# A change to a kernel

A Trainium2 kernel in raw Bass. Each change is traced through the code before it is run; then its result is given, and at the end why.

## The inputs

The reference program's inputs, by name, type and shape:

~~~text
x: float32 [1, 256, 512]
ctx_1024: float32 [1, 25088, 512]
L0_xattn_Wq: float32 [128, 512]
L0_xattn_bq: float32 [128]
L0_xattn_Wk: float32 [128, 512]
L0_xattn_bk: float32 [128]
L0_xattn_Wv: float32 [512, 512]
L0_xattn_bv: float32 [512]
L0_attn_W_kv_down: float32 [512, 128]
L0_attn_W_k_up: float32 [128, 512]
L0_attn_W_v_up: float32 [128, 512]
L0_attn_W_q: float32 [512, 512]
L0_attn_W_q_rope: float32 [512, 32]
L0_attn_W_k_rope: float32 [128, 32]
L0_attn_W_o: float32 [512, 512]
L0_ffn_gate_w: float32 [8, 512]
L0_ffn_wg: float32 [8, 512, 128]
L0_ffn_wu: float32 [8, 512, 128]
L0_ffn_wd: float32 [8, 128, 512]
~~~

## The kernel

This version passes the check below. Parts that the changes do not touch are left out, as marked.

~~~python
from contextlib import ExitStack
import concourse.bass as bass
from concourse import mybir
ALU = mybir.AluOpType
ACT = mybir.ActivationFunctionType
F32 = mybir.dt.float32
F32R = mybir.dt.float32r
BF16 = mybir.dt.bfloat16
U32 = mybir.dt.uint32
AX_X = mybir.AxisListType.X
P = 128
T = 256
D = 512
TILE = 2048
EPS = 1e-5
SC = 1.0 / float(P) ** 0.5
HALF = (slice(0, TILE // 2), slice(TILE // 2, TILE))
UNITS = [(0, list(range(8))), (1, list(range(4))), (0, list(range(8, 16)))] + \
    [(1, list(range(4 * k, 4 * k + 4))) for k in range(1, 4)]
NU = len(UNITS)
class Steps:
    def __init__(self, sem, names, inc=1):
        self.sem, self.names, self.inc, self.done = sem, list(names), inc, 0
        self.value = {n: inc * (i + 1) for i, n in enumerate(self.names)}
        assert len(self.value) == len(self.names)
    def of(self, name):
        return self.sem, self.value[name]
    def mark(self, name):
        assert self.names[self.done] == name, (self.names[self.done], name)
        self.done += 1
        return self.sem, self.inc
class Named:
    pass
def half(r):
    return slice(r * P, r * P + P)
def flat(t):
    return t.rearrange("p a b -> p (a b)")
def signals(nc, ctx, NB):
    def steps(name, names, inc=1):
        return Steps(ctx.enter_context(nc.semaphore("s_" + name)), names, inc)
    s = Named()
    tiles, last = range(NB), NB - 1
# ... lines 43 to 73 left out
    s.zh, s.zl, s.za = (steps(n, tiles) for n in ("zh", "zl", "za"))
    s.av, s.avh = (steps(n, range(NB - 2)) for n in ("av", "avh"))
    s.uph, s.upl = (steps(n, range(10)) for n in ("uph", "upl"))
    s.wqh, s.wql, s.woh, s.wol = (steps(n, range(2)) for n in ("wqh", "wql", "woh", "wol"))
    s.zs, s.zs1, s.zr = (steps(n, ["z"]) for n in ("zs", "zs1", "zr"))
    s.xb = steps("xb", range(2))
    s.av0, s.av1 = steps("av0", ["y"]), steps("av1", ["y"])
    s.ya = steps("ya", [0, (1, 0), (1, 1)])
    s.yt, s.yt_e, s.yt_l, s.xp = (steps(n, range(2)) for n in ("yt", "yt_e", "yt_l", "xp"))
    s.x1 = steps("x1", range(4))
    s.cs = steps("cs", range(2))
    s.hqh, s.hql, s.ck, s.ckv, s.qr, s.kr, s.k, s.v, s.ve = (
        steps(n, range(2)) for n in ("hqh", "hql", "ck", "ckv", "qr", "kr", "k", "v", "ve"))
    s.ka = steps("ka", [(0, 0), (0, 1), (0, 2), (0, 3), (1, 0), (1, 1), (1, 2), (1, 3)])
    s.rt = steps("rt", [(r, k) for r in range(2) for k in range(3)])
# ... lines 89 to 108 left out
def program(nc, x, ctxn, ctxt, wkt, wqt, wvt, bqk, bv, kvd, kup, vup, wq, qrope, krope, wo, gate, wg, wu, wd,
            cossin, ident, mask, iota, out):
    NB = ctxn.shape[0] // D
    last = NB - 1
    with ExitStack() as ctx:
        s = signals(nc, ctx, NB)
        def sb(name, shape, dt=F32):
            return ctx.enter_context(nc.sbuf_tensor(name, shape, dt))
        def several(name, n, shape, dt=F32):
            with ExitStack() as group:
                return [group.enter_context(nc.sbuf_tensor(f"{name}{i}", shape, dt)) for i in range(n)]
        def once(name, shape, dt=F32):
            with nc.sbuf_tensor(name, shape, dt) as t:
                return t
        ps = [ctx.enter_context(nc.psum_tensor(f"ps{i}", [P, 1024], F32)) for i in range(4)]
        def bank(i):
            return ps[i // 2][:, 512 * (i % 2):512 * (i % 2) + 512]
        bqk_s = sb("bqk_s", [P, 2])
        id_s = sb("id_s", [P, P])
        x_s = sb("x_s", [P, 2, D])
        h_s = sb("h_s", [P, 2, D])
        yTh = once("yTh", [P, 4, T], F32R)
# ... lines 131 to 133 left out
        yTl = once("yTl", [P, 4, T], F32R)
# ... lines 135 to 143 left out
        wvh = sb("wvh", [P, 4, D], F32R)
        aT, _ = several("aT", 2, [P, 4, T])
        aTl, aTh = several("aTs", 2, [P, 4, T], F32R)
        wvl = sb("wvl", [P, 4, D], F32R)
# ... lines 148 to 168 left out
        def sm(name, shape, dt=F32):
            return stream.enter_context(nc.sbuf_tensor(name, shape, dt))
# ... lines 171 to 177 left out
        wql = sm("wql", [P, 4, D], F32R)
# ... lines 179 to 190 left out
        wqh = once("wqh", [P, 4, D], F32R)
# ... lines 192 to 198 left out
        _, hqh, hql = several("hq", 3, [P, 4, T], F32R)
# ... lines 200 to 203 left out
        def sa(name, shape, dt=F32):
            return att.enter_context(nc.sbuf_tensor(name, shape, dt))
# ... lines 206 to 210 left out
        rt = rtx.enter_context(nc.sbuf_tensor("rt", [32, 3, 2, T], F32))
        cs2 = rtx.enter_context(nc.sbuf_tensor("cs2", [64, 2, T], F32))
# ... lines 213 to 223 left out
        x1, y_s = x_s, h_s
# ... lines 225 to 232 left out
        SB, TB = ((4, 6), (5, 7)), (0, 3)
        UB, IB = ((5, 7), (4, 0)), (3, 6)
        SIDES = ((2, slice(0, T)), (5, slice(T, D)))
        def stat(k, n=2):
            return st[:, k:k + n]
        def col(m, k, n=1):
            return st[:, 32 * (m % 2) + k:32 * (m % 2) + k + n]
        def raw_t(b):
            return raw1 if b == 1 else rawt
        def raw_n(b, k):
            return wst if (b, k) == (1, 1) else rawn[:, HALF[k]]
        def t_landed(b, k):
            return (s.dtb if b == 1 else s.dt)[k]
        def n_landed(b, k):
            return s.dn0 if k == 0 else s.dn1b if b == 1 else s.dn1
        def n_part(parts, spare, b, k):
            return spare[:, HALF[1]] if (b, k) == (last, 1) else parts[(2 * b + k) % 3][:]
        def up_turn(b):
            i = (b - 17) // 2
            return i if b >= 17 and b % 2 == 1 and i < len(ups) else None
        def chunks(bk):
            return bank(bk).rearrange("p (c n) -> p c n", c=4)
        def sbank(p, u):
            return bank(SB[p % 2][u])
        def weights_t(p, u):
            return (s.wta if (p, u) in s.wta.value else s.wtv).of((p, u))
        block = ctx.enter_context(nc.Block())
        @block.sync
        def _(e):
            def load_t(b, k):
                e.dma_start(raw_t(b)[:, HALF[k]], ctxt[b][:, HALF[k]]).then_inc(*t_landed(b, k).mark(b))
            def load_n(b, k):
                e.dma_start(raw_n(b, k), ctn[b][:, HALF[k]]).then_inc(*n_landed(b, k).mark(b))
            def t_split(b, k):
                e.wait_ge(*s.th.of((b, k)))
                e.wait_ge(*s.tl.of((b, k)))
            def n_split(b, k):
                e.wait_ge(*s.nh.of((b, k)))
                e.wait_ge(*s.nl.of((b, k)))
# ... lines 272 to 308 left out
                    e.dma_start(wq_s[:], wq).then_inc(*s.dwq2.mark("w"))
            n_split(last, 1)
            e.dma_start(wo_s[:], wo).then_inc(*s.dwo.mark("w"))
            wdp = [flat(wd[:, 2 * k:2 * k + 2, :]) for k in range(4)]
            e.wait_ge(*s.kp.of(last))
            e.dma_start(wds[0][:], wdp[0]).then_inc(*s.dwd[0].mark(0))
            e.wait_ge(*s.av1.of("y"))
            e.dma_start(wds[1][:], wdp[1]).then_inc(*s.dwd[1].mark(1))
            for k in range(2):
                e.wait_ge(*s.wdl.of(k))
                e.dma_start(wds[k][:], wdp[k + 2]).then_inc(*s.dwd[k].mark(k + 2))
            for i, (r, cols) in enumerate(((0, slice(0, D)), (1, SIDES[0][1]), (1, SIDES[1][1]))):
                e.wait_ge(*s.o.of(i))
                e.dma_start(outr[:, r, cols], o_s[:, r, cols]).then_inc(*s.dout.mark(i))
            e.wait_ge(*s.dout.of(2))
        @block.gpsimd
        def _(e):
            e.memset(wz[:], 0.0).then_inc(*s.wz.mark("wz"))
            e.memset(zacc[:], 0.0).then_inc(*s.pz.mark("zacc"))
            e.memset(one_s[:], 1.0).then_inc(*s.pz.mark("one"))
        @block.scalar
        def _(e):
            def copy(dst, src, scale=1.0):
                return e.activation(dst, src, ACT.Copy, scale=scale)
            def table(fn, c=1):
                return e.activation(sq[0:1, c:c + 1], sq[0:1, 0:1], fn)
            def split_t(b, k):
                e.wait_ge(*t_landed(b, k).of(b))
                if b == 1:
                    e.wait_ge(*s.kw.of(k))
                    e.wait_ge(*s.tl.of((0, k)))
                copy(th[:, HALF[k]], raw_t(b)[:, HALF[k]]).then_inc(*s.th.mark((b, k)))
            def split_n(b, k):
                e.wait_ge(*n_landed(b, k).of(b))
                if k == 0 and b >= 2:
                    e.wait_ge(*s.av.of(b - 2))
                if k == 1 and 1 <= b < last:
                    e.wait_ge(*s.avh.of(b - 1))
                copy(n_part(nh, th, b, k), raw_n(b, k)).then_inc(*s.nh.mark((b, k)))
            def key_part(b):
                e.wait_ge(*s.kp.of(b))
                e.activation(kph[:], bank(b % 2), ACT.Identity, bias=bqk_s[:, 1:2]).then_inc(*s.kph.mark(b))
            def weights(b):
                for g in range(2):
                    e.wait_ge(*s.s.of((b, g)))
                    if b and g == 0:
                        e.wait_ge(*s.zl.of(b - 1))
                        e.wait_ge(*s.za.of(b - 1))
                    gs = slice(512 * g, 512 * g + 512)
                    e.activation(zf[:, gs], bank(2 + g), ACT.Sigmoid, scale=SC).then_inc(*s.zf.mark((b, g)))
                e.wait_ge(*s.zf.of((b, 1)))
                copy(zh[b % 2][:], zf[:]).then_inc(*s.zh.mark(b))
            def query_weights(k):
                if k == 0:
                    e.wait_ge(*s.dwq2.of("w"))
                e.wait_ge(*s.th.of((last, k)))
                e.wait_ge(*s.tl.of((last, k)))
                n = slice(2 * k, 2 * k + 2)
                copy(flat(wqh[:, n]), flat(wq_s[:, n]), -0.125).then_inc(*s.wqh.mark(k))
            e.dma_start(wk_s[:], wkt).then_inc(*s.dwk.mark("w"))
            e.dma_start(id_s[:], ident).then_inc(*s.did.mark("w"))
            e.dma_start(bqk_s[:], bqk).then_inc(*s.dbk.mark("w"))
            e.wait_ge(*s.sq0.of("sq"))
# ... lines 372 to 380 left out
            e.wait_ge(*s.lnt.of(("first", 0)))
            copy(hT[:, :, 0:P], chunks(6), 2.0).then_inc(*s.lne_a.mark("first"))
            split_n(0, 0)
            split_t(1, 0)
# ... lines 385 to 402 left out
                    query_weights(0)
                i = up_turn(b)
                if i is not None:
                    e.wait_ge(*s.dup.of(i))
                    copy(ups[i][1], wst).then_inc(*s.uph.mark(i))
            weights(last)
            def sum_turned(r, bk):
                e.wait_ge(*s.yt.of(r))
                copy(yTh[:, :, half(r)], chunks(bk)).then_inc(*s.yt_e.mark(r))
            def output_weights(k):
                n = slice(2 * k, 2 * k + 2)
                copy(flat(woh[:, n]), flat(wo_s[:, n])).then_inc(*s.woh.mark(k))
            def root(m):
                e.wait_ge(*s.ln.of(("aggr", m)))
                e.activation(col(m, 14), col(m, 9), ACT.Sqrt, bias=eps_s[:]).then_inc(*s.lnq.mark(m))
            def key_copies(r, bk, part):
                src = bank(bk).rearrange("p (t n) -> p t n", t=4)
                for i in part:
                    copy(ka[64 * (i % 2):64 * (i % 2) + 32, i // 2::2, half(r)],
                         src[32 * i:32 * i + 32]).then_inc(*s.ka.mark((r, i)))
            def value_copy(r, bk):
                e.wait_ge(*s.v.of(r))
                copy(v_s[:, r, :], bank(bk)).then_inc(*s.ve.mark(r))
            def latent(r, bk):
                e.wait_ge(*s.ck.of(r))
                copy(ckv[:, half(r)], bank(bk)[:, 0:P]).then_inc(*s.ckv.mark(r))
            def query_copies(t, bk):
                e.wait_ge(*s.q.of(t))
                for i in (0, 2):
                    copy(qa[64 * (i % 2):64 * (i % 2) + 32, 2 * t + i // 2, :],
                         bank(bk)[32 * i:32 * i + 32, 0:T]).then_inc(*s.qaa.mark((t, i)))
            table(ACT.Sqrt)
            e.wait_ge(*s.av0.of("y"))
            copy(y_s[:, 0, :], bank(4)).then_inc(*s.ya.mark(0))
            sum_turned(0, 6)
            e.wait_ge(*s.dwo.of("w"))
            output_weights(0)
            root(0)
            e.wait_ge(*s.av1.of("y"))
            for w, cols in enumerate((slice(0, T), slice(T, D))):
                copy(y_s[:, 1, cols], bank(5)[:, cols]).then_inc(*s.ya.mark((1, w)))
            sum_turned(1, 7)
            output_weights(1)
            e.wait_ge(*s.dlate.of(9))
            for w, f in enumerate((-0.125, 1.0)):
                copy(cs2[:, w, :], cs_s[:], f).then_inc(*s.cs.mark(w))
            e.wait_ge(*s.lne_v.of(0))
            copy(hqh[:, :, half(0)], hT[:, :, half(0)]).then_inc(*s.hqh.mark(0))
            latent(0, 1)
            root(1)
            e.wait_ge(*s.lnt.of((1, 3)))
            copy(hT[:, 2:4, half(1)], chunks(7)[:, 2:4], 2.0).then_inc(*s.lne_a.mark(1))
            e.wait_ge(*s.lne_v.of(1))
            e.wait_ge(*s.lne_a.of(1))
            copy(hqh[:, :, half(1)], hT[:, :, half(1)]).then_inc(*s.hqh.mark(1))
            e.wait_ge(*s.k.of(0))
            key_copies(0, 4, range(1))
# ... lines 460 to 482 left out
            def weights_out(p, u):
                e.wait_ge(*s.tr.of((p, u)))
                if p >= 2:
                    e.wait_ge(*s.pv.of(p - 2))
                copy(wT[2 * (p % 2) + u][:], bank(TB[u])).then_inc(*s.wta.mark((p, u)))
# ... lines 488 to 508 left out
            def norm_high(r, bk):
                e.wait_ge(*s.lnt.of(2 + r))
                copy(hTh[:, :, half(r)], chunks(bk), 2.0).then_inc(*s.lneh.mark(r))
            def norm_full(r, bk):
                e.wait_ge(*s.lnel.of(r))
                copy(hT[:, :, half(r)], chunks(bk), 2.0).then_inc(*s.lne_a.mark(2 + r))
            def down_high(k):
                e.wait_ge(*s.dwd[k % 2].of(k))
                copy(flat(wdh[:, 2 * k:2 * k + 2]), wds[k % 2][:]).then_inc(*s.wdh.mark(k))
            def square(r, k):
                e.wait_ge(*s.gm.of((r, k)))
                if r:
                    e.wait_ge(*s.it.of((r - 1, k)))
                e.activation(g2[k][:], gm[k][:], ACT.Square).then_inc(*s.g2.mark((r, k)))
            def turned(r, k):
                e.wait_ge(*s.ti.of((r, k)))
                if r:
                    e.wait_ge(*s.wd.of((r - 1, k)))
                copy(ith[k][:], bank(IB[k])).then_inc(*s.ith.mark((r, k)))
# ... lines 528 to 546 left out
        def _(e):
            def split_t(b, k):
                n = HALF[k]
                e.wait_ge(*t_landed(b, k).of(b))
                e.wait_ge(*s.th.of((b, k)))
                if b == 1:
                    e.wait_ge(*(s.kl.of("kl") if k == 0 else s.kp.of(0)))
                e.tensor_tensor(tl[:, n], raw_t(b)[:, n], th[:, n], ALU.subtract).then_inc(*s.tl.mark((b, k)))
            def split_n(b, k):
                e.wait_ge(*n_landed(b, k).of(b))
                e.wait_ge(*s.nh.of((b, k)))
                if k == 0 and b >= 2:
                    e.wait_ge(*s.av.of(b - 2))
                if k == 1 and 1 <= b < last:
                    e.wait_ge(*s.avh.of(b - 1))
                if (b, k) == (last, 1):
                    e.wait_ge(*s.kp.of(last))
                e.tensor_tensor(n_part(nl, tl, b, k), raw_n(b, k), n_part(nh, th, b, k),
                                ALU.subtract).then_inc(*s.nl.mark((b, k)))
            def key_part(b):
                e.wait_ge(*s.kph.of(b))
                e.scalar_tensor_tensor(out=kpl[:], in0=bank(b % 2), scalar=bqk_s[:, 1:2], in1=kph[:],
                                       op0=ALU.add, op1=ALU.subtract).then_inc(*s.kpl.mark(b))
            def weights(b):
                e.wait_ge(*s.zh.of(b))
                e.tensor_tensor(zl[b % 2][:], zf[:], zh[b % 2][:], ALU.subtract).then_inc(*s.zl.mark(b))
            def weight_sum(b):
                e.wait_ge(*s.zf.of((b, 1)))
                e.wait_ge(*(s.za.of(b - 1) if b else s.pz.of("zacc")))
                e.tensor_tensor(zacc[:], zacc[:], zf[:], ALU.add).then_inc(*s.za.mark(b))
            def query_weights(k):
                n = slice(2 * k, 2 * k + 2)
                e.wait_ge(*s.wqh.of(k))
                e.scalar_tensor_tensor(out=flat(wql[:, n]), in0=flat(wq_s[:, n]), scalar=-0.125, in1=flat(wqh[:, n]),
                                       op0=ALU.mult, op1=ALU.subtract).then_inc(*s.wql.mark(k))
            e.memset(eps_s[:], EPS).then_inc(*s.eps.mark("eps"))
            e.memset(sq[:], 1.0).then_inc(*s.sq0.mark("sq"))
# ... lines 584 to 599 left out
            for r in range(2):
                e.tensor_scalar(h_s[:, r, :], x_s[:, r, :], mv[:, r, 0:1], stat(26 + r, 1),
                                ALU.subtract, ALU.mult).then_inc(*s.lnh.mark(("first", r)))
            e.wait_ge(*s.wkh.of("w"))
            e.tensor_tensor(wkl[:], wk_s[:], wkh[:], ALU.subtract).then_inc(*s.wkl.mark("w"))
            split_t(0, 0)
            e.wait_ge(*s.lnt.of(("first", 1)))
            e.tensor_scalar(hT[:, :, P:T], chunks(7), 2.0, None, ALU.mult).then_inc(*s.lne_v.mark("first"))
            split_t(0, 1)
            split_n(0, 0)
            e.wait_ge(*s.qph.of("q"))
            e.scalar_tensor_tensor(out=qpl[:], in0=bank(6)[:, 0:T], scalar=bqk_s[:, 0:1], in1=qph[:],
                                   op0=ALU.add, op1=ALU.subtract).then_inc(*s.qpl.mark("q"))
            key_part(0)
            split_t(1, 0)
            split_t(1, 1)
            for b in range(NB - 1):
# ... lines 617 to 629 left out
                if i is not None:
                    e.wait_ge(*s.uph.of(i))
                    e.tensor_tensor(ups[i][2], wst, ups[i][1], ALU.subtract).then_inc(*s.upl.mark(i))
            weights(last)
            weight_sum(last)
            e.wait_ge(*s.za.of(last))
            e.tensor_reduce(zsum[:], zacc[:].rearrange("p (j n) -> p n j", j=4), AX_X, ALU.add).then_inc(*s.zs.mark("z"))
            def sum_turned(r, bk):
                e.wait_ge(*s.yt_e.of(r))
                if r == 0:
                    e.wait_ge(*s.zs.of("z"))
                e.tensor_tensor(yTl[:, :, half(r)], chunks(bk), yTh[:, :, half(r)],
                                ALU.subtract).then_inc(*s.yt_l.mark(r))
            def output_weights(k):
                n = slice(2 * k, 2 * k + 2)
                e.wait_ge(*s.woh.of(k))
                e.tensor_tensor(flat(wol[:, n]), flat(wo_s[:, n]), flat(woh[:, n]), ALU.subtract).then_inc(*s.wol.mark(k))
            def norm_stats(m, bk):
                r = m % 2
                e.tensor_tensor(x1[:, r, :], bank(bk), x1[:, r, :], ALU.add).then_inc(*s.x1.mark(m))
                e.wait_ge(*s.x1.of(m))
                e.bn_stats(col(m, 0, 6), x1[:, r, :]).then_inc(*s.ln.mark(("stats", m)))
                e.wait_ge(*s.ln.of(("stats", m)))
                e.bn_aggr(col(m, 8, 2), col(m, 0, 6)).then_inc(*s.ln.mark(("aggr", m)))
                e.wait_ge(*s.ln.of(("aggr", m)))
                e.tensor_scalar(col(m, 12), col(m, 9), EPS, None, ALU.add).then_inc(*s.ln.mark(("eps", m)))
            def norm_rows(m):
                r = m % 2
                e.wait_ge(*s.lnq.of(m))
                e.reciprocal(col(m, 16), col(m, 14)).then_inc(*s.ln.mark(("rec", m)))
                e.wait_ge(*s.ln.of(("rec", m)))
                e.scalar_tensor_tensor(out=col(m, 18), in0=col(m, 12), scalar=col(m, 16), in1=col(m, 14),
                                       op0=ALU.mult, op1=ALU.add).then_inc(*s.ln.mark(("add", m)))
                e.wait_ge(*s.ln.of(("add", m)))
                e.reciprocal(col(m, 20), col(m, 18)).then_inc(*s.ln.mark(("inv", m)))
                e.wait_ge(*s.ln.of(("inv", m)))
                e.tensor_scalar(h_s[:, r, :], x1[:, r, :], col(m, 8), col(m, 20),
                                ALU.subtract, ALU.mult).then_inc(*s.lnh.mark(m))
            def query_low(r):
                e.wait_ge(*s.hqh.of(r))
                e.tensor_tensor(hql[:, :, half(r)], hT[:, :, half(r)], hqh[:, :, half(r)],
                                ALU.subtract).then_inc(*s.hql.mark(r))
            def rope(r, bk):
                n = half(r)
                e.wait_ge(*s.kr.of(r))
                if r == 0:
                    e.wait_ge(*s.cs.of(1))
                for k in range(2):
                    a = bank(bk)[32 * k:32 * k + 32, 0:T].rearrange("p (w n) -> p w n", w=2)
                    e.tensor_tensor(rt[:, k, :, n], a, cs2[32 * k:32 * k + 32, :, n],
                                    ALU.mult).then_inc(*s.rt.mark((r, k)))
                e.wait_ge(*s.rt.of((r, 1)))
                e.tensor_tensor(rt[:, 2, :, n], rt[:, 0, :, n], rt[:, 1, :, n], ALU.add).then_inc(*s.rt.mark((r, 2)))
            def spread(r, u):
                n = half(r)
                if u == 0:
                    e.wait_ge(*s.rt.of((r, 2)))
                d = qk[64 * u + 32:64 * u + 64, :, n].rearrange("p (w s) n -> p w s n", w=2)
                a = rt[:, 2, :, n].rearrange("p w (o n) -> p w o n", o=1).to_broadcast([32, 2, 8, P])
                e.tensor_copy(d, a).then_inc(*s.ro.mark((r, u)))
            def query_copies(t, bk):
                e.wait_ge(*s.q.of(t))
                for i in (1, 3):
                    e.tensor_copy(qa[64 * (i % 2):64 * (i % 2) + 32, 2 * t + i // 2, :],
                                  bank(bk)[32 * i:32 * i + 32, 0:T]).then_inc(*s.qav.mark((t, i)))
            sum_turned(0, 6)
            e.wait_ge(*s.zs1.of("z"))
            e.tensor_copy(zcol[:], bank(0)[:, 0:2]).then_inc(*s.zr.mark("z"))
            e.wait_ge(*s.zr.of("z"))
            e.wait_ge(*s.dlate.of(9))
            for r in range(2):
                e.scalar_tensor_tensor(out=x_s[:, r, :], in0=bv_s[:], scalar=zcol[:, r:r + 1], in1=x_s[:, r, :],
                                       op0=ALU.mult, op1=ALU.add).then_inc(*s.xb.mark(r))
            output_weights(0)
            e.wait_ge(*s.xp.of(0))
            e.wait_ge(*s.xb.of(1))
            norm_stats(0, 2)
            norm_rows(0)
            sum_turned(1, 7)
            e.wait_ge(*s.lnt.of(0))
            e.tensor_scalar(hT[:, :, half(0)], chunks(0), 2.0, None, ALU.mult).then_inc(*s.lne_v.mark(0))
            output_weights(1)
            query_low(0)
            e.wait_ge(*s.xp.of(1))
            norm_stats(1, 3)
            norm_rows(1)
            e.wait_ge(*s.lnt.of((1, 1)))
            e.tensor_scalar(hT[:, 0:2, half(1)], chunks(0)[:, 0:2], 2.0, None, ALU.mult).then_inc(*s.lne_v.mark(1))
            rope(0, 2)
            query_low(1)
# ... lines 720 to 726 left out
            def maxima(p):
                c = 4 // (UNITS[p][0] + 1)
                for u in range(2):
                    e.wait_ge(*s.ss.of((p, u)))
                    e.tensor_reduce(sm_s[:, 2 * p + u, 4:4 + c], sbank(p, u).rearrange("p (c n) -> p c n", c=c),
                                    AX_X, ALU.min).then_inc(*s.mx.mark((p, u)))
            def weights_out(p, u):
                e.wait_ge(*s.tr.of((p, u)))
                if p in (2, 3):
                    e.wait_ge(*s.pv.of(p - 2))
                e.tensor_copy(wT[2 * (p % 2) + u][:], bank(TB[u])).then_inc(*s.wtv.mark((p, u)))
            def sums(qt):
                p = max(p for p in range(NU) if UNITS[p][0] == qt)
                e.wait_ge(*s.ex.of((p, 1, 3 if qt == 0 else 1)))
                e.reciprocal(einv[:, qt, :], esum[:, qt, :]).then_inc(*s.rc.mark(("inv", qt)))
                e.wait_ge(*s.rc.of(("inv", qt)))
                e.tensor_copy(eexp, einv[:, qt, :].rearrange("p (h o) -> p h o", o=1).to_broadcast([P, 16, 32])
                              ).then_inc(*s.rc.mark(("wide", qt)))
            src = [bank(1 + qt).rearrange("p (t n) -> p t n", t=4) for qt in range(2)]
            r4 = rr[:].rearrange("p (t n) -> p t n", t=4)
            def out_high(qt):
                e.wait_ge(*s.rrs.of(qt))
                e.wait_ge(*s.pv.of(2 if qt == 0 else 5))
                e.tensor_tensor(aTh[:, :, half(qt)], src[qt], r4, ALU.mult).then_inc(*s.ah.mark(qt))
            def out_low(qt):
                n = half(qt)
                e.tensor_tensor(aT[:, :, n], src[qt], r4, ALU.mult).then_inc(*s.ae.mark(qt))
                e.wait_ge(*s.ae.of(qt))
                e.tensor_tensor(aTl[:, :, n], aT[:, :, n], aTh[:, :, n], ALU.subtract).then_inc(*s.al.mark(qt))
            maxima(0)
            query_copies(2, 2)
# ... lines 758 to 778 left out
            def norm_low(r, bk):
                n = half(r)
                e.wait_ge(*s.lneh.of(r))
                e.scalar_tensor_tensor(out=hTl[:, :, n], in0=chunks(bk), scalar=2.0, in1=hTh[:, :, n],
                                       op0=ALU.mult, op1=ALU.subtract).then_inc(*s.lnel.mark(r))
            def down_low(k):
                n = slice(2 * k, 2 * k + 2)
                e.wait_ge(*s.wdh.of(k))
                e.tensor_tensor(flat(wdl[:, n]), wds[k % 2][:], flat(wdh[:, n]), ALU.subtract).then_inc(*s.wdl.mark(k))
            def route(r, bk):
                e.wait_ge(*s.lg.of(r))
                e.tensor_copy(lg[:, r, :], bank(bk)[:, 0:8]).then_inc(*s.gt.mark(("copy", r)))
                e.wait_ge(*s.gt.of(("copy", r)))
                e.max(mx[:, r, :], lg[:, r, :]).then_inc(*s.gt.mark(("max", r)))
                e.wait_ge(*s.gt.of(("max", r)))
                e.max_index(ix[:, r, :], mx[:, r, :], lg[:, r, :]).then_inc(*s.gt.mark(("index", r)))
                e.wait_ge(*s.gt.of(("index", r)))
                e.tensor_copy(ixf[:, r:r + 1], ix[:, r, 0:1]).then_inc(*s.gt.mark(("float", r)))
                e.wait_ge(*s.gt.of(("float", r)))
                e.tensor_scalar(oh[:, r, :], io_s[:], ixf[:, r:r + 1], None, ALU.is_equal).then_inc(*s.gt.mark(("hot", r)))
            def square(r, k):
                hot = oh[:, r, 4 * k:4 * k + 4].rearrange("p (e o) -> p e o", o=1).to_broadcast([P, 4, P])
                e.wait_ge(*s.gu.of((r, k, 0)))
                if k == 0:
                    e.wait_ge(*s.gt.of(("hot", r)))
                if r:
                    e.wait_ge(*s.it.of((r - 1, k)))
                e.scalar_tensor_tensor(out=gm[k][:].rearrange("p (e n) -> p e n", e=4),
                                       in0=bank(UB[k][0]).rearrange("p (e n) -> p e n", e=4), scalar=0.0, in1=hot,
                                       op0=ALU.max, op1=ALU.mult).then_inc(*s.gm.mark((r, k)))
            def inter(r, k):
                e.wait_ge(*s.g2.of((r, k)))
                e.wait_ge(*s.gu.of((r, k, 1)))
                if r:
                    e.wait_ge(*s.ti.of((r - 1, k)))
                e.tensor_tensor(it[k][:], bank(UB[k][1]), g2[k][:], ALU.mult).then_inc(*s.it.mark((r, k)))
            def turned(r, k):
                e.wait_ge(*s.ith.of((r, k)))
                e.tensor_tensor(itl[k][:], bank(IB[k]), ith[k][:], ALU.subtract).then_inc(*s.itl.mark((r, k)))
            def result(i, r, step, b, cols):
                e.wait_ge(*s.wd.of(step))
                e.tensor_tensor(o_s[:, r, cols], b, x1[:, r, cols], ALU.add).then_inc(*s.o.mark(i))
            norm_low(0, 6)
            e.wait_ge(*s.wo.of(1))
# ... lines 823 to 848 left out
        def _(e):
            def mm(o, w, x, start, stop):
                return e.matmul(o, w, x, start=start, stop=stop)
            KEYS = [(wkh, th), (wkl, th), (wkh, tl)]
            def key(b, i, c):
                w, t = KEYS[i]
                return mm(bank(b % 2), w[:, c * P:(c + 1) * P], t[:, c * 512:(c + 1) * 512],
                          (i, c) == (0, 0), (i, c) == (2, 3))
            def keys(b):
                for i in range(3):
                    for c in range(4):
                        if c % 2 == 0 and i != 1:
                            e.wait_ge(*(s.th if i == 0 else s.tl).of((b, c // 2)))
                        m = key(b, i, c)
                m.then_inc(*s.kp.mark(b))
            def score(b, i, j):
                k, w = [(kph, qph), (kph, qpl), (kpl, qph)][i]
                return mm(bank(2 + j // 2)[:, T * (j % 2):T * (j % 2) + T], k[:, j * P:(j + 1) * P], w[:],
                          i == 0 and j % 2 == 0, i == 2 and j % 2 == 1)
            def scores(b):
                e.wait_ge(*s.kph.of(b))
                e.wait_ge(*s.zf.of((b - 1, 1)))
                for j in range(4):
                    for i in range(3):
                        if (i, j) == (2, 0):
                            e.wait_ge(*s.kpl.of(b))
                        m = score(b, i, j)
                    if j % 2:
                        m.then_inc(*s.s.mark((b, j // 2)))
            def value(b, j, r, i):
                z, parts, spare = [(zh, nh, th), (zl, nh, th), (zh, nl, tl)][i]
                n = n_part(parts, spare, b, j // 2)[:, (j % 2) * D:(j % 2) * D + D]
                return mm(bank(4 + r), z[b % 2][:, j * T + r * P:j * T + r * P + P], n,
                          (b, i, j) == (0, 0, 0), (b, i, j) == (last, 2, 3))
            def value_waits(b, k, i):
                if i == 0:
                    if k == 0:
                        e.wait_ge(*s.zh.of(b))
                    e.wait_ge(*s.nh.of((b, k)))
                elif i == 2:
                    e.wait_ge(*s.nl.of((b, k)))
                elif k == 0:
                    e.wait_ge(*s.zl.of(b))
            def values(b):
                for i in (0, 2, 1):
                    value_waits(b, 0, i)
                    for j in range(2 if b == 0 else 1):
                        for r in range(2):
# ... lines 897 to 902 left out
                for j in (2, 3):
                    for r in range(2):
                        for i in range(3):
                            if (j, r, i) in ((2, 0, 0), (2, 0, 2)):
                                value_waits(b, 1, i)
                            m = value(b, j, r, i)
                m.then_inc(*s.av.mark(b))
            def row_values(b, r, js, waits):
                for i in (0, 2, 1):
                    if waits:
                        value_waits(b, 0, i)
                    for j in (0, 1):
                        value(b, j, r, i)
                for j in js:
                    for i in range(3):
                        if waits and j == 2 and i != 1:
                            value_waits(b, 1, i)
                        m = value(b, j, r, i)
                return m
            def transposes(src, r, bk):
                for k in range(4):
                    m = e.transpose(bank(bk)[:, k * P:(k + 1) * P], src[:, r, k * P:(k + 1) * P], id_s[:])
                return m
            e.wait_ge(*s.wz.of("wz"))
# ... lines 927 to 959 left out
            for i in range(3):
                if i:
                    e.wait_ge(*(s.qpl.of("q") if i == 1 else s.kpl.of(0)))
                for j in range(4):
                    m = score(0, i, j)
# ... lines 965 to 978 left out
                keys(b + 1)
                if b < NB - 2:
                    values(b)
            row_values(last - 1, 0, (2, 3), True)
            scores(last)
            row_values(last - 1, 1, (2,), False)
            row_values(last, 0, (2, 3), True).then_inc(*s.av0.mark("y"))
            for i in range(3):
                value(last - 1, 3, 1, i)
            def project_v(r, bk):
                e.wait_ge(*s.yt_e.of(r))
                for i, (t, w) in enumerate(((yTh, wvh), (yTh, wvl), (yTl, wvh))):
                    if i == 2:
                        e.wait_ge(*s.yt_l.of(r))
                    for c in range(4):
                        m = mm(bank(bk), t[:, c, half(r)], w[:, c, :], (i, c) == (0, 0), (i, c) == (2, 3))
                m.then_inc(*s.xp.mark(r))
            def project(o, w, n):
                for c in range(4):
                    m = mm(o, w[:, c, :], hT[:, c, n], c == 0, c == 3)
                return m
            def latents(r, b_c, b_q, b_k, b_v):
                n = half(r)
                project(bank(b_c)[:, 0:P], kvd_s, n).then_inc(*s.ck.mark(r))
                e.wait_ge(*s.x1.of(r))
                project(bank(b_q)[:, 0:P], qr_s, n).then_inc(*s.qr.mark(r))
                e.wait_ge(*s.ckv.of(r))
                mm(bank(b_q)[:, P:T], kr_s[:], ckv[:, n], True, True).then_inc(*s.kr.mark(r))
                for t in range(4):
                    m = mm(bank(b_k)[:, P * t:P * t + P], kup_s[:, P * t:P * t + P], ckv[:, n], t == 0, t == 3)
                m.then_inc(*s.k.mark(r))
                values_up(r, b_v, 0)
            def values_up(r, b_v, k):
                w = slice(T * k, T * k + T)
                return mm(bank(b_v)[:, w], ckv[:, half(r)], vup_s[:, w], k == 0, k == 1)
            def query(t, bk):
                n = half(t)
                for i, (w, h) in enumerate(((wqh, hqh), (wql, hqh), (wqh, hql))):
                    if t == 0:
                        for step in ((s.hqh, s.wqh), (s.wql,), (s.hql,))[i]:
                            e.wait_ge(*step.of(1))
                    for c in range(4):
                        m = mm(bank(bk)[:, 0:T], w[:, c, n], h[:, c, :], (i, c) == (0, 0), (i, c) == (2, 3))
                m.then_inc(*s.q.mark(t))
            e.wait_ge(*s.ya.of(0))
            transposes(y_s, 0, 6).then_inc(*s.yt.mark(0))
            for i in (0, 2, 1):
                value(last, 0, 1, i)
            e.wait_ge(*s.zs.of("z"))
            e.wait_ge(*s.pz.of("one"))
            for r in range(2):
                m = mm(bank(0)[:, r:r + 1], zsum[:, half(r)], one_s[:], True, True)
            m.then_inc(*s.zs1.mark("z"))
            e.wait_ge(*s.upl.of(1))
            e.wait_ge(*s.zf.of((last, 1)))
            project_v(0, 2)
            for j in (1, 2, 3):
                for i in range(3):
                    m = value(last, j, 1, i)
            m.then_inc(*s.av1.mark("y"))
            for k in range(4):
                if k % 2 == 0:
                    e.wait_ge(*s.ya.of((1, k // 2)))
                m = e.transpose(bank(7)[:, k * P:(k + 1) * P], y_s[:, 1, k * P:(k + 1) * P], id_s[:])
            m.then_inc(*s.yt.mark(1))
            e.wait_ge(*s.lnh.of(0))
            e.wait_ge(*s.zr.of("z"))
            transposes(h_s, 0, 0).then_inc(*s.lnt.mark(0))
            project_v(1, 3)
            e.wait_ge(*s.lne_v.of(0))
            latents(0, 1, 2, 4, 6)
            e.wait_ge(*s.lnh.of(1))
            for k in range(4):
                e.transpose(bank(0 if k < 2 else 7)[:, k * P:(k + 1) * P], h_s[:, 1, k * P:(k + 1) * P],
                            id_s[:]).then_inc(*s.lnt.mark((1, k)))
            values_up(0, 6, 1).then_inc(*s.v.mark(0))
            e.wait_ge(*s.lne_v.of(1))
            e.wait_ge(*s.lne_a.of(1))
            latents(1, 5, 7, 3, 0)
            values_up(1, 0, 1).then_inc(*s.v.mark(1))
            query(0, 1)
            query(1, 5)
            e.wait_ge(*s.rt.of((0, 2)))
            query(2, 2)
            def head_scores(p):
                qt, heads = UNITS[p]
                n = P * (qt + 1)
                for i, h in enumerate(heads):
                    u, k = h % 2, i // 2
                    rows = slice(64 * u, 64 * u + 64)
                    mm(sbank(p, u)[:, n * k:n * k + n], qa[rows, h // 2, half(qt)], ka[rows, h // 2, 0:n],
                       i < 2, False)
                c = 512 // n
                for u in range(2):
                    o = sbank(p, u).rearrange("p (c n) -> p c n", c=c)[:, :, n - P:n]
                    mm(o, mk_s[:, 1, :], mk_s[:, 0:1, :].to_broadcast([P, c, P]), False, True).then_inc(*s.ss.mark((p, u)))
            def weights_turn(p):
                for u in range(2):
                    e.wait_ge(*s.ex.of((p, u, 4 // (UNITS[p][0] + 1) - 1)))
                    if p:
                        e.wait_ge(*weights_t(p - 1, u))
                    for c in range(4):
                        m = e.transpose(bank(TB[u])[:, c * P:c * P + P], w_s[2 * (p % 2) + u][:, c * P:c * P + P], id_s[:])
                    m.then_inc(*s.tr.mark((p, u)))
            def head_values(p):
                qt, heads = UNITS[p]
                for kt in range(qt + 1):
                    for i, h in enumerate(heads):
                        u, t, d = h % 2, h // 4, 32 * (h % 4)
                        c = (i // 2) * (qt + 1) + kt
                        m = mm(bank(1 + qt)[d:d + 32, t * P:t * P + P], v_s[:, kt, 32 * h:32 * h + 32],
                               wT[2 * (p % 2) + u][:, c * P:c * P + P], (t, kt) == (0, 0), (t, kt) == (3, qt))
                m.then_inc(*s.pv.mark(p))
            def sums_spread(qt, bk):
                e.wait_ge(*s.rc.of(("wide", qt)))
                for t in range(4):
                    m = mm(bank(bk)[:, P * t:P * t + P], eexp[:, 4 * t:4 * t + 4, :].rearrange("p h o -> p (h o)"),
                           id_s[:], t == 0, t == 3)
                m.then_inc(*s.rr.mark(qt))
            def project_o(r, bk):
                n = half(r)
                e.wait_ge(*s.ah.of(r))
                for i, (t, w) in enumerate(((aTh, woh), (aTh, wol), (aTl, woh))):
                    if i == 2:
                        e.wait_ge(*s.al.of(r))
                    for c in range(4):
                        m = mm(bank(bk), t[:, c, n], w[:, c, :], (i, c) == (0, 0), (i, c) == (2, 3))
                m.then_inc(*s.wo.mark(r))
# ... lines 1107 to 1144 left out
            def logits(r, bk):
                e.wait_ge(*s.lne_a.of(2 + r))
                for c in range(4):
                    m = mm(bank(bk)[:, 0:8], hT[:, c, half(r)], gate_s[:, c, :], c == 0, c == 3)
                m.then_inc(*s.lg.mark(r))
            def experts_up(r, k, j):
                wh, wl = ((wgh, wgl), (wuh, wul))[j]
                n = 0
                for c in range(4):
                    for w, h in ((wh, hTh), (wl, hTh), (wh, hTl)):
                        n += 1
                        m = mm(bank(UB[k][j]), h[:, c, half(r)], flat(w[:, c, 4 * k:4 * k + 4, :]), n == 1, n == 12)
                m.then_inc(*s.gu.mark((r, k, j)))
            def turn(r, k):
                e.wait_ge(*s.it.of((r, k)))
                for c in range(4):
                    m = e.transpose(bank(IB[k])[:, c * P:c * P + P], it[k][:, c * P:c * P + P], id_s[:])
                m.then_inc(*s.ti.mark((r, k)))
            def down(r, k, o, cols, wait_weights=False):
                e.wait_ge(*s.ith.of((r, k)))
                e.wait_ge(*s.itl.of((r, k)))
                for i in range(4):
                    x_ = 4 * k + i
                    if wait_weights and i % 2 == 0:
                        e.wait_ge(*s.wdl.of(x_ // 2))
                    n = half(i)
                    for j, (t, w) in enumerate(((ith, wdh), (ith, wdl), (itl, wdh))):
                        m = mm(o, t[k][:, n], w[:, x_, cols], (x_, j) == (0, 0), (x_, j) == (7, 2))
                return m
# ... lines 1174 to 1212 left out
def kernel(**inputs):
# ... lines 1214 to 1219 left out
    def chunked(w):
        return c(w.reshape(4, P, -1).transpose(1, 0, 2))
# ... lines 1222 to 1224 left out
    def swapped(w):
        s = np.concatenate([w[:, 16:], w[:, :16]], 1)
        return np.concatenate([w, s, w, s], 1)
# ... lines 1228 to 1232 left out
    arrays = {
# ... lines 1234 to 1255 left out
        "iota": c(np.tile(np.arange(8, dtype=np.float32), (P, 1))),
# ... lines 1257 to 1259 left out
    for name, a in arrays.items():
        feed[f"in_{name}"] = a
        args.append(nc.dram_tensor(f"in_{name}", a.shape, mybir.dt.from_np(a.dtype), kind="ExternalInput").ap())
    args.append(nc.dram_tensor("out_0", (1, T, D), F32, kind="ExternalOutput").ap())
# ... lines 1264 to 1267 left out
~~~

## The check

Each version is built for the chip and then run in the instruction-level simulator with its race detector on. The run must end, and the outputs must be finite and agree with the reference within bounds. A version can fail by a data race, a semaphore race, a deadlock, NaN or inf, wrong values, a read of memory that it has not written, or a refusal by the build. The simulator fills memory that was never written with NaN and refuses most reads of bytes that still belong to an earlier tile. The race detector takes semaphore waits and drains, with what follows from them, as order. Queue order serves between TensorE's matmuls and transposes, except in the row-tile case below; on another engine it does not order a compute instruction's write after an earlier compute instruction's read, whatever the distance. It also counts as data races, when nothing orders them, two engines on one PSUM bank and 32-partition quadrant, reads included; two matmuls from different row tiles of one tiling mode into one bank and quadrant; and two Pool instructions in which different Q7 cores both read or both write the same 16 partitions, the cores being counted from each operand's start partition. A wait on an engine's compute instruction covers its earlier compute instructions. Most reads of SBUF or PSUM bytes last written under another tensor's name are refused, padding included.

## Change 1, to the kernel above

~~~diff
--- before.py
+++ after.py
@@ -77,9 +77,10 @@
     s.wqh, s.wql, s.woh, s.wol = (steps(n, range(2)) for n in ("wqh", "wql", "woh", "wol"))
     s.zs, s.zs1, s.zr = (steps(n, ["z"]) for n in ("zs", "zs1", "zr"))
     s.xb = steps("xb", range(2))
-    s.av0, s.av1 = steps("av0", ["y"]), steps("av1", ["y"])
+    s.av0, s.av1 = steps("av0", ["y"]), steps("av1", range(2))
     s.ya = steps("ya", [0, (1, 0), (1, 1)])
-    s.yt, s.yt_e, s.yt_l, s.xp = (steps(n, range(2)) for n in ("yt", "yt_e", "yt_l", "xp"))
+    s.yt, s.yt_e = (steps(n, [0, (1, 0), (1, 1)]) for n in ("yt", "yt_e"))
+    s.yt_l, s.xp = (steps(n, range(2)) for n in ("yt_l", "xp"))
     s.x1 = steps("x1", range(4))
     s.cs = steps("cs", range(2))
     s.hqh, s.hql, s.ck, s.ckv, s.qr, s.kr, s.k, s.v, s.ve = (
@@ -312,7 +313,7 @@
             wdp = [flat(wd[:, 2 * k:2 * k + 2, :]) for k in range(4)]
             e.wait_ge(*s.kp.of(last))
             e.dma_start(wds[0][:], wdp[0]).then_inc(*s.dwd[0].mark(0))
-            e.wait_ge(*s.av1.of("y"))
+            e.wait_ge(*s.av1.of(1))
             e.dma_start(wds[1][:], wdp[1]).then_inc(*s.dwd[1].mark(1))
             for k in range(2):
                 e.wait_ge(*s.wdl.of(k))
@@ -406,9 +407,9 @@
                     e.wait_ge(*s.dup.of(i))
                     copy(ups[i][1], wst).then_inc(*s.uph.mark(i))
             weights(last)
-            def sum_turned(r, bk):
-                e.wait_ge(*s.yt.of(r))
-                copy(yTh[:, :, half(r)], chunks(bk)).then_inc(*s.yt_e.mark(r))
+            def sum_turned(step, r, c, bk):
+                e.wait_ge(*s.yt.of(step))
+                copy(yTh[:, c, half(r)], chunks(bk)[:, c]).then_inc(*s.yt_e.mark(step))
             def output_weights(k):
                 n = slice(2 * k, 2 * k + 2)
                 copy(flat(woh[:, n]), flat(wo_s[:, n])).then_inc(*s.woh.mark(k))
@@ -434,14 +435,15 @@
             table(ACT.Sqrt)
             e.wait_ge(*s.av0.of("y"))
             copy(y_s[:, 0, :], bank(4)).then_inc(*s.ya.mark(0))
-            sum_turned(0, 6)
+            sum_turned(0, 0, slice(0, 4), 6)
             e.wait_ge(*s.dwo.of("w"))
             output_weights(0)
             root(0)
-            e.wait_ge(*s.av1.of("y"))
             for w, cols in enumerate((slice(0, T), slice(T, D))):
+                e.wait_ge(*s.av1.of(w))
                 copy(y_s[:, 1, cols], bank(5)[:, cols]).then_inc(*s.ya.mark((1, w)))
-            sum_turned(1, 7)
+            for w in range(2):
+                sum_turned((1, w), 1, slice(2 * w, 2 * w + 2), 7)
             output_weights(1)
             e.wait_ge(*s.dlate.of(9))
             for w, f in enumerate((-0.125, 1.0)):
@@ -635,7 +637,7 @@
             e.wait_ge(*s.za.of(last))
             e.tensor_reduce(zsum[:], zacc[:].rearrange("p (j n) -> p n j", j=4), AX_X, ALU.add).then_inc(*s.zs.mark("z"))
             def sum_turned(r, bk):
-                e.wait_ge(*s.yt_e.of(r))
+                e.wait_ge(*s.yt_e.of((1, 1) if r else 0))
                 if r == 0:
                     e.wait_ge(*s.zs.of("z"))
                 e.tensor_tensor(yTl[:, :, half(r)], chunks(bk), yTh[:, :, half(r)],
@@ -875,11 +877,11 @@
                         m = score(b, i, j)
                     if j % 2:
                         m.then_inc(*s.s.mark((b, j // 2)))
-            def value(b, j, r, i):
+            def value(b, j, r, i, cols=slice(0, D)):
                 z, parts, spare = [(zh, nh, th), (zl, nh, th), (zh, nl, tl)][i]
-                n = n_part(parts, spare, b, j // 2)[:, (j % 2) * D:(j % 2) * D + D]
-                return mm(bank(4 + r), z[b % 2][:, j * T + r * P:j * T + r * P + P], n,
-                          (b, i, j) == (0, 0, 0), (b, i, j) == (last, 2, 3))
+                n = n_part(parts, spare, b, j // 2)[:, (j % 2) * D:(j % 2) * D + D][:, cols]
+                return mm(bank(4 + r)[:, cols], z[b % 2][:, j * T + r * P:j * T + r * P + P], n,
+                          (b, i, j) == (0, 0, 0), (b, r, i, j) == (last, 0, 1, 3) or (b, r, i, j, cols.stop) == (last, 1, 2, 3, D))
             def value_waits(b, k, i):
                 if i == 0:
                     if k == 0:
@@ -917,7 +919,15 @@
                     for i in range(3):
                         if waits and j == 2 and i != 1:
                             value_waits(b, 1, i)
-                        m = value(b, j, r, i)
+                        value(b, j, r, i)
+            def last_values(r):
+                for i in (0, 2, 1):
+                    for j in range(4):
+                        if j == 0:
+                            value_waits(last, 0, i)
+                        if j == 2 and i != 1:
+                            value_waits(last, 1, i)
+                        m = value(last, j, r, i)
                 return m
             def transposes(src, r, bk):
                 for k in range(4):
@@ -982,17 +992,20 @@
             row_values(last - 1, 0, (2, 3), True)
             scores(last)
             row_values(last - 1, 1, (2,), False)
-            row_values(last, 0, (2, 3), True).then_inc(*s.av0.mark("y"))
+            last_values(0).then_inc(*s.av0.mark("y"))
             for i in range(3):
                 value(last - 1, 3, 1, i)
-            def project_v(r, bk):
-                e.wait_ge(*s.yt_e.of(r))
-                for i, (t, w) in enumerate(((yTh, wvh), (yTh, wvl), (yTl, wvh))):
+            value(last, 0, 1, 0)
+            def project_v(r, bk, part):
+                for i in part:
+                    t, w = ((yTh, wvh), (yTh, wvl), (yTl, wvh))[i]
                     if i == 2:
                         e.wait_ge(*s.yt_l.of(r))
                     for c in range(4):
+                        if i == 0 and c % 2 == 0:
+                            e.wait_ge(*s.yt_e.of((1, c // 2) if r else 0))
                         m = mm(bank(bk), t[:, c, half(r)], w[:, c, :], (i, c) == (0, 0), (i, c) == (2, 3))
-                m.then_inc(*s.xp.mark(r))
+                return m
             def project(o, w, n):
                 for c in range(4):
                     m = mm(o, w[:, c, :], hT[:, c, n], c == 0, c == 3)
@@ -1014,16 +1027,23 @@
             def query(t, bk):
                 n = half(t)
                 for i, (w, h) in enumerate(((wqh, hqh), (wql, hqh), (wqh, hql))):
-                    if t == 0:
-                        for step in ((s.hqh, s.wqh), (s.wql,), (s.hql,))[i]:
-                            e.wait_ge(*step.of(1))
                     for c in range(4):
                         m = mm(bank(bk)[:, 0:T], w[:, c, n], h[:, c, :], (i, c) == (0, 0), (i, c) == (2, 3))
                 m.then_inc(*s.q.mark(t))
+            def first_query(r, part):
+                for i in part:
+                    w, h = ((wqh, hqh), (wql, hqh), (wqh, hql))[i]
+                    if r == 0 and i < 2:
+                        e.wait_ge(*(s.wqh, s.wql)[i].of(1))
+                    if i != 1:
+                        e.wait_ge(*(s.hql if i else s.hqh).of(r))
+                    for c in range(4):
+                        m = mm(bank(1)[:, half(r)], w[:, c, 0:P], h[:, c, half(r)], (r, i, c) == (0, 0, 0), (r, i, c) == (1, 2, 3))
+                return m
             e.wait_ge(*s.ya.of(0))
             transposes(y_s, 0, 6).then_inc(*s.yt.mark(0))
-            for i in (0, 2, 1):
-                value(last, 0, 1, i)
+            value(last, 0, 1, 2)
+            value(last, 0, 1, 1)
             e.wait_ge(*s.zs.of("z"))
             e.wait_ge(*s.pz.of("one"))
             for r in range(2):
@@ -1031,32 +1051,41 @@
             m.then_inc(*s.zs1.mark("z"))
             e.wait_ge(*s.upl.of(1))
             e.wait_ge(*s.zf.of((last, 1)))
-            project_v(0, 2)
-            for j in (1, 2, 3):
+            value(last, 1, 1, 0)
+            project_v(0, 2, range(3)).then_inc(*s.xp.mark(0))
+            value(last, 1, 1, 1)
+            value(last, 1, 1, 2)
+            for i in range(3):
+                value(last, 2, 1, i)
+            for w, cols in enumerate((slice(0, T), slice(T, D))):
                 for i in range(3):
-                    m = value(last, j, 1, i)
-            m.then_inc(*s.av1.mark("y"))
+                    m = value(last, 3, 1, i, cols)
+                m.then_inc(*s.av1.mark(w))
             for k in range(4):
                 if k % 2 == 0:
                     e.wait_ge(*s.ya.of((1, k // 2)))
                 m = e.transpose(bank(7)[:, k * P:(k + 1) * P], y_s[:, 1, k * P:(k + 1) * P], id_s[:])
-            m.then_inc(*s.yt.mark(1))
+                if k % 2:
+                    m.then_inc(*s.yt.mark((1, k // 2)))
+            project_v(1, 3, (0,))
             e.wait_ge(*s.lnh.of(0))
             e.wait_ge(*s.zr.of("z"))
             transposes(h_s, 0, 0).then_inc(*s.lnt.mark(0))
-            project_v(1, 3)
+            project_v(1, 3, (1, 2)).then_inc(*s.xp.mark(1))
             e.wait_ge(*s.lne_v.of(0))
             latents(0, 1, 2, 4, 6)
+            first_query(0, (0,))
             e.wait_ge(*s.lnh.of(1))
             for k in range(4):
                 e.transpose(bank(0 if k < 2 else 7)[:, k * P:(k + 1) * P], h_s[:, 1, k * P:(k + 1) * P],
                             id_s[:]).then_inc(*s.lnt.mark((1, k)))
             values_up(0, 6, 1).then_inc(*s.v.mark(0))
+            first_query(0, (1, 2))
             e.wait_ge(*s.lne_v.of(1))
             e.wait_ge(*s.lne_a.of(1))
             latents(1, 5, 7, 3, 0)
             values_up(1, 0, 1).then_inc(*s.v.mark(1))
-            query(0, 1)
+            first_query(1, range(3)).then_inc(*s.q.mark(0))
             query(1, 5)
             e.wait_ge(*s.rt.of((0, 2)))
             query(2, 2)
~~~

### Trace

1. The hunks, in order.
- `signals`: `av1` goes from one step to `range(2)`; `yt` and `yt_e` go from two steps to `[0, (1, 0), (1, 1)]`; `yt_l` and `xp` stay at two.
- Sync: the `wds[1]` load waits on `av1.of(1)`.
- Scalar `sum_turned(step, r, c, bk)` copies a chunk range of a bank into `yTh`. The two row-1 copies of bank 5 now each wait on `av1.of(w)`. Row 1 of bank 7 is copied in two parts.
- Vector `sum_turned` waits on `yt_e` `0` or `(1, 1)`.
- Tensor `value` gains `cols` and a new stop rule; `row_values` loses its return use; `last_values(r)` is new.
- Tensor `project_v(r, bk, part)` is divided, with waits on `yt_e` per chunk pair.
- Tensor `query(0, 1)` becomes `first_query(r, part)` on bank 1, in halves of 128 columns.
- The order of bank 5 matmuls changes; `value(last, 3, 1, i, cols)` runs in two column halves, each marking `av1`; `yt` is marked after every second transpose into bank 7; `project_v(1, 3, …)` is split around the `h_s` transposes.

2. Semaphore values. `av1`: step 0 has value 1, step 1 has value 2; marks come from `w` = 0, then 1. `yt`: `0` is 1, `(1, 0)` is 2, `(1, 1)` is 3; marks are after the bank 6 transposes, after k = 1 and after k = 3 into bank 7. `yt_e`: the Scalar marks are `0`, `(1, 0)`, `(1, 1)`, in list order, so the `mark` assertion holds. The printed users of `av1`, `yt` and `yt_e` all use names in the new lists. Whether an omitted line still uses an old name cannot be seen.

3. Bank 6, row 0. `last_values(0)` runs i in (0, 2, 1), j in 0..3; its last matmul is (i, j) = (1, 3), where the new stop rule `(b, r, i, j) == (last, 0, 1, 3)` is true. It increments `av0`, Scalar copies bank 4 to `y_s[:, 0]`, and four transposes fill bank 6 before `yt` reaches 1. Is bank 6 touched by two engines at once? Scalar reads after `yt.of(0)`, Vector after `yt_e.of(0)`, and no transposes follow until `values_up(0, 6, …)`, which sits behind `lne_v.of(0)`; Vector issues that only after `sum_turned(0, 6)`, and Scalar's read precedes the `yt_e` wait. This closes.

4. Bank 5, row 1, the matmul coverage. For b = `last`, r = 1 the pieces are (j, i): (0,0), (0,2), (0,1), (1,0), (1,1), (1,2), (2,0..2), then (3,0..2) on columns 0:256 and (3,0..2) on 256:512. All twelve (j, i) pairs are covered, none twice. The stop rule fires at (last, 1, 2, 3) with `cols.stop` 512, the final matmul. No arithmetic fault here.

5. Bank 5, the reader. The writer of the first half runs `m = value(last, 3, 1, i, cols)` with `cols` = 0:256, then `m.then_inc(*s.av1.mark(0))`, so `av1` becomes 1. The tensor queue then goes directly to `value(last, 3, 1, 0, slice(256, 512))`, which writes `bank(5)[:, 256:512]`; no wait stands between them. Scalar does `e.wait_ge(*s.av1.of(0))`, value 1, then `copy(y_s[:, 1, 0:256], bank(5)[:, 0:256])`.

Are these different banks? `ps[i]` is `[P, 1024]` F32 and `bank(5)` is `ps[2][:, 512:1024]`: 512 fp32 per partition, 2 KiB, one whole hardware bank, over all four quadrants. The columns are disjoint, but the Trainium skill's page on PSUM states that a TensorE write and a ScalarE read of one bank and quadrant collide whether or not the bytes are the same, and that the hardware does not arbitrate.

Does anything order the second-half matmuls against this read? They would have to wait on `ya` `(1, 0)` before writing; the first such wait, `e.wait_ge(*s.ya.of((1, k // 2)))`, is on the transposes after them. Conversely the copy would have to wait for `av1` 2, which only w = 1 does. Neither line closes it: the three matmuls of the second half and the first copy are unordered. Before the change the wait on `av1.of("y")` came after the last matmul, so no PE write was outstanding.

6. Bank 7, the same question for the transposes. After k = 1, `yt` reaches 2 and PE goes on to k = 2, whose wait is `ya.of((1, 1))`. Scalar issues both `ya` copies first, then `sum_turned((1, 0), 1, slice(0, 2), 7)` waits for `yt` = 2 and reads `chunks(7)[:, 0:2]`, columns 0:256. The transposes k = 2, 3 write columns 256:512 of bank 7 once `ya` is 3, which happens before that read is issued; nothing makes them wait for the read, and the read does not wait for `yt` 3. A second unordered pair on one bank and quadrant.

7. Is step 6 in fact closed by Scalar's order? `ya` `(1, 1)` is released by the earlier copy, so it lets PE in rather than holding it back. The read needs only `yt` = 2. It stays open. By contrast the `h_s` row-1 transposes put their halves in banks 0 and 7, where the readers by halves meet no writer.

8. Remaining places, briefly. `project_v(1, 3, (0,))` waits `yt_e` 2, then 3, and bank 3 was last read by Sigmoid, covered by the wait on `zf.of((last, 1))`. `yTl` row 1 is read only in i = 2, after `yt_l.of(1)`.

Is there a cycle? Scalar's `root(0)` waits on Vector's `norm_stats(0, 2)`, which needs `xp` 0, marked by PE before `av1`; Vector's `norm_rows(0)` needs `root(0)`. The loop does not close on itself.

9. `first_query(0, (0,))` writes `bank(1)[:, 0:128]` with start, after `latents` has waited on `ckv.of(0)`, hence after Scalar's read of the same columns. Its r = 1 part writes columns 128:256 without start; the start at r = 0 cleared the bank's bits, so they are overwritten and then summed. `hqh`, `hql`, `wqh` and `wql` are each waited for before first use.

10. Weighing. Semaphore values, matmul coverage and waits for data hold. The faults are the two cross-engine accesses to one bank, bank 5 first (step 5) and bank 7 after it (step 6). Both lack order on every schedule, so the race detector should report bank 5, Scalar's read of columns 0:256 against the matmuls into 256:512. Forecast: a data race by PSUM bank conflict.

Verdict before the run: it fails with a data race (chance of passing: 3 in 100).

### Result

The version failed with a data race.

~~~text
PsumBankConflict: PSUM bank conflict (core 0): Activation READ(ps2) and the earlier PE WRITE(ps2) both use PSUM bank 5, partitions 0-31, and nothing orders them: the earlier instruction is PE instruction #2407 and engine Activation is only synchronized with PE instructions through #2404.
Prior Instruction I-6279 :  PE Matmult out=[dt.float32@ps2_set+768:[[1024, 128], [1, 256]]] in=[dt.float32r@tl_set+1792:[[2048, 128], [1, 256]], dt.float32r@zh0_set+896:[[1024, 128], [1, 128]]] start_tensor_calc=False stop_tensor_calc=True tile_size=(128, 128) tile_position=(0, 0)  update:S[s_av1]++1
Current Instruction I-1716 : ACT Activation wait:S[s_av1]>=1 out=[dt.float32@h_s_set+512:[[1024, 128], [1, 256]]] in=[dt.float32@ps2_set+512:[[1024, 128], [1, 256]], 0, 1, 0] func=ActivationFunctionType.Copy  update:S[s_ya]++1
~~~

## Trying a fix

Step 5 found this fault. Activation I-1716 is its copy of `bank(5)[:, 0:256]` (ps2+512), which waits on `s_av1` >= 1; PE I-6279 is its last second-half matmul (ps2+768). Bank 5 needs Scalar to wait for `av1` 2; step 6's bank 7 likewise needs `yt` 3.

~~~diff
--- before.py
+++ after.py
@@ -409,5 +409,5 @@
             weights(last)
             def sum_turned(step, r, c, bk):
-                e.wait_ge(*s.yt.of(step))
+                e.wait_ge(*s.yt.of((1, 1) if r else 0))
                 copy(yTh[:, c, half(r)], chunks(bk)[:, c]).then_inc(*s.yt_e.mark(step))
             def output_weights(k):
@@ -441,5 +441,5 @@
             root(0)
             for w, cols in enumerate((slice(0, T), slice(T, D))):
-                e.wait_ge(*s.av1.of(w))
+                e.wait_ge(*s.av1.of(1))
                 copy(y_s[:, 1, cols], bank(5)[:, cols]).then_inc(*s.ya.mark((1, w)))
             for w in range(2):
~~~

Scalar's bank 5 reads now follow the last value matmul, and its row-1 bank 7 reads follow the fourth transpose; both awaited increments come from PE without needing those reads, so no cycle arises. Counts stay as marked. The halved copies, paired `yt_e` waits, divided projection and `first_query` remain. The remaining risk is a hidden fault in the reordered matmuls or a left-out line that relied on the old order. Chance of passing: 88 in 100.

The patched version passed the check.

The pass confirms the two waits together; neither was tested alone, and no chip run was made. Both cure races and give up overlap: the first bank 5 copy with the second-half matmuls, the first bank 7 copy with transposes k = 2, 3. "without needing those reads" is false of `yt` 3: it needs both bank 5 copies, which Scalar issues first. For bank 7, Tensor could instead wait on `yt_e` `(1, 0)` before k = 2; that was not run.

## Why change 1 failed

The deciding rule is bank × quadrant, not bytes. The check states it, and so does the Trainium skill's page on PSUM, which measured collisions at disjoint columns. Before the change, one mark after the last value matmul protected bank 5 and one after the fourth transpose protected bank 7.

A chip would be harmed whenever the accesses overlap: that page reports `PSUM_COLLISION` and mostly wrong data for the reader. That overlap is not run here.

The trace in hindsight. The forecast was right, and step 5 decided it. The result confirms that disjoint columns do not help. Step 6 overstates one order: "which happens before that read is issued". `ya` reaches 3 when the second bank 5 copy completes, while the read waits only for `yt` 2, so neither is fixed first; its unordered pair on bank 7 still stands. The message does not name that pair, and that it would be reported on its own is not run. The patched version orders both pairs.

To carry over. When one completion mark on a PSUM result is split so that a reader starts on the first columns, check whether TensorE still writes the same bank and quadrant after that mark with nothing ordering those writes against the read; disjoint columns give no protection.
